# A change to a kernel

A Trainium2 kernel in raw Bass. Each change is traced through the code before it is run; then its result is given, and at the end why.

## The inputs

From the reference program:

~~~python
kernel_name = 'mk_gnn_ffn_d2_gnn_r8_d787f3'
~~~

The reference program's inputs, by name, type and shape:

~~~text
x: float32 [6250, 256]
src: int32 [106250]
dst: int32 [106250]
edge_weight: float32 [106250]
L0_ffn_Wr: float32 [256, 8]
L0_ffn_br: float32 [8]
L0_ffn_ln_g: float32 [8, 256]
L0_ffn_ln_b: float32 [8, 256]
L0_ffn_W1: float32 [8, 256, 1024]
L0_ffn_b1: float32 [8, 1024]
L0_ffn_W2: float32 [8, 1024, 256]
L0_ffn_b2: float32 [8, 256]
L1_gnn_W1: float32 [256, 256]
L1_gnn_b1: float32 [256]
L1_gnn_W2: float32 [256, 256]
L1_gnn_b2: float32 [256]
L1_gnn_gamma: float32 [256]
L1_gnn_beta: float32 [256]
L1_ffn_attention_mask: float32 [8, 1, 1, 512]
L1_ffn_wr: float32 [256, 1]
L1_ffn_br: float32 [1]
L1_ffn_w1: float32 [256, 1024]
L1_ffn_b1: float32 [1024]
L1_ffn_w2: float32 [1024, 256]
L1_ffn_b2: float32 [256]
~~~

## The kernel

This version passes the check below. Parts that the changes do not touch are left out, as marked.

~~~python
from contextlib import ExitStack
import concourse.bass as bass
from concourse import mybir
P = 128
ALU = mybir.AluOpType
ACT = mybir.ActivationFunctionType
F32 = mybir.dt.float32
BF16 = mybir.dt.bfloat16
I32 = mybir.dt.int32
I16 = mybir.dt.int16
AX = mybir.AxisListType
FAR = 1.0e6
EPS = 1.0e-5
IN_RANGE = "computed on the chip from counts, within its range for any input"
class Chain:
    def __init__(self, engine, sem):
        self.engine, self.sem, self.n, self.loop, self.k = engine, sem, 0, None, 0
    def __call__(self, instruction):
# ... lines 19 to 22 left out
        else:
            self.k += 1
            it, first, per = self.loop
            self.engine.wait_ge(self.sem, (it - first) * per + (self.n + self.k))
# ... lines 27 to 33 left out
def gnn_program(nc, x, src, dst, edge_weight, Wr, br, ln_g, ln_b, W1, b1, W2, b2,
                gW1, gb1, gW2, gb2, gamma, beta, fwr, fbr, fw1, fb1, fw2, fb2, out):
    N, D = x.shape
    E = src.shape[0]
    NE, H = W1.shape[0], W1.shape[2]
    T = -(-N // P)
    LAST = N - (T - 1) * P
    KC = D // P
    HC = H // P
    NBLK = -(-E // P)
    TAIL = E - (NBLK - 1) * P
    U = 16
# ... lines 46 to 49 left out
    NIT = -(-NIS // P)
    NIP = NIT * P
    W = D + 2
    EP = 125
    EC = E // EP
    assert EP * EC == E and EP < P
# ... lines 56 to 63 stand in the diff
    FPAD = T * P + P
    with ExitStack() as ctx:
# ... lines 66 to 71 left out
        raw = dram("edges_as_given", [NBLK, 3, P], I32)
        rec = dram("edge_blocks", [NBLK, 3, P], I32)
# ... lines 74 to 79 left out
        WORK = 4900
        SMALL = 2260
        reg_a = sb("reg_a", [P, NE * KC * H])
        reg_b = sb("reg_b", [P, NE * HC * D])
        tables = sb("tables", [P, 6 * NIP])
        work = sb("work", [P, WORK])
        small = sb("small", [P, SMALL])
        IOTA = sb("iota", [P, P])
        IDENT = sb("ident", [P, P])
        ONES = sb("ones", [P, P])
        TRI = sb("tri", [P, P])
        TRIB = sb("trib", [P, 2, P], BF16)
        PT = sb("param_t", [P, P])
        WRS = sb("wrs", [P, KC, NE])
        B2B = sb("b2_rows", [P, NE * D])
        BRB = sb("brb", [P, NE + 1])
        rows = sb("rows", [1, 3, NIP], I16)
# ... lines 97 to 109 stand in the diff
        RF = ta[:, NIP:NIP + NIT * 2 * P].rearrange("p (k a j) -> p k a j", k=NIT, a=2)
        CD = work[:, 0:NIP]
        DREL = tables[:, 0:NIP]
        WT = tables[:, NIP:2 * NIP]
        SRCI = tables[:, 2 * NIP:3 * NIP].bitcast(I32)
        SB = tables[:, 3 * NIP:4 * NIP]
        OUT_OF = tables[:, 4 * NIP:5 * NIP]
        CS = tables[:, 5 * NIP:6 * NIP]
        fw1s = tables[:, 0:KC * H].rearrange("p (c h) -> p c h", c=KC)
        fw2s = tables[:, KC * H:KC * H + HC * D].rearrange("p (c d) -> p c d", c=HC)
        ROW_D, ROW_SA, ROW_SB = range(3)
        def carve(start, *sizes):
            views, at = [], start
            for n in sizes:
                views.append(work[:, at:at + n])
                at += n
            assert at <= WORK
            return views
# ... lines 128 to 135 left out
        XR, XT, ZB = carve(0, 2 * CH * D, 2 * D, 2 * D)
        XR = XR.rearrange("p (s t d) -> p s t d", s=2, d=D)
        XT = XT.rearrange("p (s c n) -> p s c n", s=2, c=KC)
        ZB = ZB.rearrange("p (s d) -> p s d", s=2)
        TE = T * NE
        LG, PR, EQ, OHB, TOT, INC, TI = carve(0, TE, TE, TE, 2 * TE, 2 * TE, 2 * TE, 4 * T)
        A_OH = work[:, 0:4 * P]
        B_OH, C_OH = work[:, 3 * TE:3 * TE + 8 * NT], work[:, 3 * TE + 8 * NT:3 * TE + 12 * NT]
        assert 4 * P <= 2 * TE and 12 * NT <= 4 * TE
# ... lines 145 to 149 left out
        PR3, EQ3, LG3 = (a_.rearrange("p (t e) -> p t e", e=NE) for a_ in (PR, EQ, LG))
        OH1, OH2 = (OHB[:, k * TE:(k + 1) * TE].rearrange("p (t e) -> p t e", e=NE) for k in range(2))
# ... lines 152 to 163 stand in the diff
        GB1B, GB2B, GAMB, BETB, FB2B, FWRB = (tb[:, 2 * KC * D + k * D:2 * KC * D + (k + 1) * D] for k in range(6))
        FBR = BRB[:, NE:NE + 1]
        gate_t, gidx_t, sidx_t = (slot_t[:, k * (NT + 2):(k + 1) * (NT + 2)] for k in range(3))
        gidx_t, sidx_t = gidx_t.bitcast(I32), sidx_t.bitcast(I32)
# ... lines 168 to 171 left out
        BOH = sm(4 * 26).bitcast(BF16).rearrange("p (s n) -> p s n", s=4)
        STG, PIDX = sm(U).bitcast(I32), sm(U).bitcast(I32)
# ... lines 174 to 176 left out
        MV = sm(4 * T).rearrange("p (s t k) -> p s t k", s=2, k=2)
        MV6 = sm(2 * 6 * CH).rearrange("p (s t k) -> p s t k", s=2, k=6)
        SQ, RS, NB = (sm(2 * T).rearrange("p (s t) -> p s t", s=2) for _ in range(3))
        DO, DI, T1 = sm(T), sm(T), sm(T)
        EPSC, ZEROC, PCOL = sm(1), sm(1), sm(1)
# ... lines 182 to 188 left out
        VAL = sm(T)
        WV = sm(T)
        RM, PK = sm(T), sm(2 * T).rearrange("p (s t) -> p s t", s=2)
        DESC, TOFF, TLN, PB = (sm(NE) for _ in range(4))
        TLI = sm(NE).bitcast(I32)
# ... lines 194 to 199 left out
        ps = [ctx.enter_context(nc.psum_tensor(f"bank{k}", [P, 512], F32)) for k in range(8)]
        sems = {}
        def z(name):
            if name not in sems:
                sems[name] = ctx.enter_context(nc.semaphore(name))
            return sems[name]
# ... lines 206 to 209 left out
        def load_offsets(engine, row, i, most, n=4):
# ... lines 211 to 218 left out
        PE_, DVE_, SP_, ACT_ = (mybir.EngineType.PE, mybir.EngineType.DVE, mybir.EngineType.SP,
                                mybir.EngineType.Activation)
        block = ctx.enter_context(nc.Block())
        NORMS = dict(ln0=("a", 0), ln1=("a", 1), ln3=("a", 2), ln5=("a", 3), ln2=("b", 0), ln4=("b", 1))
        def norms(tag, what, c=0):
            which, before = NORMS[tag]
# ... lines 225 to 229 left out
        def rows_out(k, before, n=None):
# ... lines 231 to 234 left out
        CONST = 7
# ... lines 236 to 240 left out
        MOE = dict(tag="moe", tiles=NT, tiles_before=0, bias=4 * NE, gelu=ACT.Gelu, table=xn2_t, target=x2_t)
        FFN = dict(tag="ffn", tiles=NFT, tiles_before=NT, bias=4 * NE + NE * HC, gelu=ACT.Gelu_apprx_tanh, table=xn4_t, target=out)
        TILES_BEFORE = dict(rt=0, c1=T, c2=2 * T)
        BEFORE = dict(p1=NI, p2=2 * NI)
        def expert(engine, j):
            return nc.values_load_multi_w_load_instructions(
                etab[0:1, bass.ds(j, 1)], engines=[engine], min_val=0, max_val=NE - 1,
                skip_runtime_bounds_check_because=IN_RANGE)[1][0]
        def per_node(a_, n=NE):
            return a_.rearrange("p (t o) -> p t o", o=1).to_broadcast([P, a_.shape[1], n])
        def per_column(a_, n):
            return a_.rearrange("p (o d) -> p o d", o=1).to_broadcast([P, n, a_.shape[1]])
# ... lines 253 to 267 left out
        def _(sp):
# ... lines 269 to 277 left out
            sp.dma_start(X[0:LAST, T - 1, :], x[(T - 1) * P:N, :]).then_inc(z(f"x_in{NCH - 1}"), 16)
# ... lines 279 to 288 left out
            for a in (ln_g.rearrange("e (c p) -> (e c) p", p=P), ln_b.rearrange("e (c p) -> (e c) p", p=P),
                      b1.rearrange("e (c p) -> (e c) p", p=P), fb1.rearrange("(c p) -> c p", p=P)):
                sp.dma_start(PT[r:r + a.shape[0], :], a).then_inc(z("par_in"), 16)
                r += a.shape[0]
            sp.dma_start(WRS[:, :, :], Wr.rearrange("(c p) e -> p c e", p=P)).then_inc(z("par_in"), 16)
            sp.dma_start(B2B[:], row1(b2.rearrange("e d -> (e d)"), NE * D)).then_inc(z("par_in"), 16)
            sp.dma_start(BRB[:, 0:NE], row1(br, NE)).then_inc(z("par_in"), 16)
            sp.dma_start(FBR, row1(fbr, 1)).then_inc(z("par_in"), 16)
            message_loads(sp, SP_, 0)
# ... lines 298 to 302 left out
                    sp.wait_ge(*norms("ln2", "norm", c - 2))
                    sp.dma_start(nodes(xn2_t, c - 3), XR[:, (c - 3) % 2, :, :]).then_inc(z(f"rows_out{(c - 3) % 2}"), 16)
# ... lines 305 to 316 stand in the diff
                sp.dma_start(X[:, c * CH:(c + 1) * CH, :], nodes(x2_t, c)).then_inc(z(f"x_in{c}"), 16)
            for l, a in enumerate((gW1, gW2)):
# ... lines 319 to 330 left out
            sp.dma_start(fw1s[:, :, :], fw1.rearrange("(c p) h -> p c h", p=P)).then_inc(z("fw_in"), 16)
            sp.dma_start(fw2s[:, :, :], fw2.rearrange("(c p) d -> p c d", p=P)).then_inc(z("fw_in"), 16)
# ... lines 333 to 338 left out
            sp.dma_start(out[(T - 1) * P:N, :], X[0:LAST, T - 1, :]).then_inc(z("sum_out"), 16)
# ... lines 340 to 342 left out
            for k in range(2):
                sp.wait_ge(z(f"net_added{k}"), 16 * ((NT + NFT) // 2))
        @block.gpsimd
        def _(pool):
            g = nc.gpsimd
            ok = dict(allow_small_or_imprecise_dtypes=True)
            g.iota(IOTA[:], [[1, P]], base=0, channel_multiplier=0, **ok).then_inc(z("const"), 1)
            g.iota(J7, [[P, NIT]], base=0, channel_multiplier=1, **ok).then_inc(z("const"), 1)
            g.iota(PCOL, [[0, 1]], base=0, channel_multiplier=1, **ok).then_inc(z("const"), 1)
            g.memset(ONES[:], 1.0).then_inc(z("const"), 1)
            g.memset(IDENT[:], 0.0).then_inc(z("const"), 1)
            pool.wait_ge(z("const"), 5)
            g.affine_select(out=IDENT[:], in_=IDENT[:], compare_op=ALU.not_equal, fill=1.0, base=0,
                            pattern=[[1, P]], channel_multiplier=-1).then_inc(z("const"), 1)
            g.affine_select(out=TRI[:], in_=ONES[:], compare_op=ALU.is_gt, fill=0.0, base=0,
                            pattern=[[1, P]], channel_multiplier=-1).then_inc(z("const"), 1)
            pool.wait_ge(z("rec_in"), 9 * 16)
            pool.wait_ge(z("disorder_set"), 1)
            with pool.If(disorder(POOL_) > 0):
# ... lines 362 to 364 left out
                with pool.Fori(0, NBLK) as b_:
                    pool.dma_start(EDGE[:, :], raw[bass.ds(b_, 1), :, :].rearrange("b a j -> j (b a)"),
                                   allow_slow_non_contiguous=True).then_inc(z("fix_in"), 16)
                    pool.wait_ge(z("fix_idx"), b_ + 1)
                    pool.sem_inc(z("turn"), 1)
                    for a_ in range(3):
                        pool.wait_ge(z("const"), CONST)
# ... lines 372 to 376 left out
                    pool.wait_ge(z("fix_in"), b_ * 64 + 80)
# ... lines 378 to 384 left out
            with pool.Fori(0, NI, U) as i0:
                for u in range(U):
                    pool.wait_ge(z("m_row"), i0 + u + 1)
                    pool.wait_ge(z("m_idx"), i0 + u + 1)
                    pool.sem_inc(z("turn"), 1)
                    pool.wait_ge(z("const"), CONST)
                    g.indirect_dma_start(msgs, bass.IndirectOffsetOnAxis(ap=PIDX[:, u:u + 1], axis=0),
                                         G[:, u, :], None, bounds_check=E - 1, oob_is_err=False
                                         ).then_inc(z(f"ring_dma{u}"), 16)
# ... lines 394 to 429 stand in the diff
                        if u % 8 == 0:
                            pool.wait_ge(z(f"{tag}_stg"), i0 + u + 8)
                        if not first:
                            pool.wait_ge(z(f"{tag}_mm"), i0 + u + 1 - U)
                        if u % 8 == 0 or not first:
                            pool.sem_inc(z("turn"), 1)
                        pool.wait_ge(z("const"), CONST)
                        g.indirect_dma_start(G[:, u, 0:D], None, table,
                                             bass.IndirectOffsetOnAxis(ap=STG[:, u:u + 1], axis=0)
# ... lines 439 to 442 left out
            def chunk(c):
                w_ = slice(c * CH, (c + 1) * CH)
                return X[:, w_, :], ACC[:, w_, 0:D]
# ... lines 446 to 450 left out
            for k in range(2):
                pool.wait_ge(*rows_out(k, 0))
# ... lines 453 to 459 stand in the diff
            gathers("p1", conv1_t)
            pool.wait_ge(z("tail_in"), 8 * 16)
            pool.wait_ge(*norms("ln3", "norm", NCH))
            g.tensor_tensor(X, X, per_column(BETB, T), ALU.add).then_inc(z("beta_in"), 1)
# ... lines 464 to 467 left out
            for c in range(NCH):
                x_, h = chunk(c)
                pool.wait_ge(*norms("ln5", "norm", c + 1))
                g.tensor_tensor(h, h, per_column(GAMB, CH), ALU.mult).then_inc(z("scaled"), 1)
# ... lines 472 to 481 left out
        def _(act):
            a = nc.scalar
            astep = Chain(act, z("a_step"))
            def ln_std(tag, c, s=0):
                act.wait_ge(*norms(tag, "var", c + 1))
                a.activation(SQ[:, s, c * CH:(c + 1) * CH], MV[:, s, c * CH:(c + 1) * CH, 1], ACT.Sqrt,
                             bias=EPSC).then_inc(norms(tag, "std")[0], 1)
            def ln_apply(tag, c, src, dst_, s=0, between=None):
                act.wait_ge(*norms(tag, "scale", c + 1))
                for i in range(CH):
                    t = c * CH + i
                    ins = a.activation(dst_(i), src(i), ACT.Identity, bias=NB[:, s, t:t + 1], scale=RS[:, s, t:t + 1])
                    if between is not None:
                        between(t)
                ins.then_inc(norms(tag, "norm")[0], 1)
# ... lines 497 to 521 left out
            with act.Fori(U, NI, U) as i0:
                message_body(i0, False)
            message_loads(act, ACT_, 1)
# ... lines 525 to 527 left out
            def scale_onehots(tag, tiles, steps, value):
                for n in range(steps):
                    s, t = n // T, n % T
                    act.wait_ge(z(f"{tag}_oh"), n + 1)
                    a.activation(B_OH[:, n % 4, 0:tiles], C_OH[:, n % 4, 0:tiles], ACT.Copy, scale=IDT[:, t:t + 1])
# ... lines 533 to 555 stand in the diff
                        if not first:
                            for u in range(h, h + 8):
                                act.wait_ge(z(f"ring_dma{u}"), i0 + BEFORE[tag])
                        a.copy(STG[:, h:h + 8], SRCI[:, bass.ds(i0 + h, 8)]).then_inc(z(f"{tag}_stg"), 8)
                body(0, True)
                with act.Fori(U, NI, U) as i0:
# ... lines 562 to 624 left out
        def _(v):
            step = Chain(v, z("v_step"))
            def ln_stats(tag, c, src_, s=0):
                if c:
                    v.wait_ge(*norms(tag, "var", c))
                for i in range(CH):
                    ins = v.bn_stats(MV6[:, s, i, :], src_(i))
                step(ins)
                for i in range(CH):
                    ins = v.bn_aggr(MV[:, s, c * CH + i, :], MV6[:, s, i, :])
                ins.then_inc(norms(tag, "var")[0], 1)
# ... lines 636 to 640 left out
            def ln_scale(tag, c, s=0, extra=None):
                w_ = slice(c * CH, (c + 1) * CH)
# ... lines 643 to 649 left out
                v.scalar_tensor_tensor(n, MV[:, s, w_, 0], -1.0, r, ALU.mult, ALU.mult).then_inc(norms(tag, "scale")[0], 1)
# ... lines 651 to 657 left out
            v.engine_nop().then_inc(z("pads_set"), 1)
# ... lines 659 to 663 left out
            v.wait_ge(z("const"), 7)
            v.tensor_copy(TRIB[:, 0, :], TRI[:])
            v.tensor_scalar(TRIB[:, 1, :], TRI[:], -1.0, 1.0, ALU.mult, ALU.add)
            v.tensor_scalar(SGN, IOTA[:, 1:T], -0.5, None, ALU.add).then_inc(z("small_set"), 1)
# ... lines 668 to 684 left out
            v.engine_nop().then_inc(z("counted_d"), 1)
# ... lines 686 to 688 left out
            v.engine_nop().then_inc(z("counted_s"), 1)
# ... lines 690 to 745 left out
            v.engine_nop().then_inc(z("blocks_set"), 1)
            step(v.tensor_copy(DISORDER, ps[0][:, T + 1:T + 2]))
            v.engine_nop().then_inc(z("disorder_set"), 1)
            with v.If(disorder(DVE_) > 0):
                fix = Chain(v, z("fix_step"))
                with v.Fori(0, NBLK) as b_:
                    fix.enter(b_, 0, 9)
                    v.wait_ge(z("fix_in"), b_ * 64 + 32)
                    v.wait_ge(z("fix_rank"), b_ * 2 + 1)
# ... lines 755 to 758 left out
                    v.wait_ge(z("fix_rank"), b_ * 2 + 2)
# ... lines 760 to 770 left out
            row_out(lambda o_, i_: v.tensor_scalar(o_, i_, float(D), None, ALU.mult).then_inc(z("row_used"), 1),
                    rows[0:1, ROW_D, :])
            to_rows(ATC)
            row_out(lambda o_, i_: v.tensor_copy(o_, i_).then_inc(z("row_used"), 1), CD)
            v.wait_ge(z("totals_s"), 1)
            attributes(ps[0][:, 52:52 + T + 1], source=True)
            v.engine_nop().then_inc(z("starts_set"), 1)
            to_rows(ATB)
            row_out(lambda o_, i_: v.tensor_scalar(o_, i_, float(D + 1), None, ALU.mult).then_inc(z("row_used"), 1),
                    rows[0:1, ROW_SA, :])
            to_rows(ATK)
            row_out(lambda o_, i_: v.tensor_copy(o_, i_).then_inc(z("row_used"), 1), rows[0:1, ROW_SB, :])
            to_rows(ATC)
            row_out(lambda o_, i_: v.tensor_copy(o_, i_).then_inc(z("row_used"), 1), CS)
            v.wait_ge(z("row_used"), 10)
            v.engine_nop().then_inc(z("rows_set"), 5)
# ... lines 787 to 817 left out
            def message_body(i0, first):
                for u in range(U):
                    i = i0 + u
                    onehots(i + 1, u + 1, not (first and u < 3))
                    if u % 8 == 0:
                        if not first:
                            for w_ in range(u, u + 8):
                                v.wait_ge(z(f"ring_dma{w_}"), i0)
                        v.tensor_copy(G[:, u:u + 8, D + 1], SRCI[:, bass.ds(i, 8)]).then_inc(z("m_src"), 8)
# ... lines 827 to 840 left out
            def s_onehots(i):
                w_ = i % U
# ... lines 843 to 845 left out
                v.tensor_tensor(rel, G[:, w_:w_ + 4, D + 1], CS[:, i:i + 4], ALU.subtract).then_inc(z("s_rel"), 4)
# ... lines 847 to 863 left out
            def inv_root(tag, r, y):
                v.engine_nop().then_inc(z(f"{tag}_y"), 1)
# ... lines 866 to 868 left out
            def invert(tag, tiles, steps):
# ... lines 870 to 878 left out
                step(v.tensor_scalar(r, ps[2][:, 0:tiles], 1.0, 0.0, ALU.subtract, ALU.max))
                step(v.tensor_copy(gidx_t[:, 0:tiles], r))
                step(v.tensor_scalar(free, ps[2][:, 0:tiles], 0.0, SC[:, 0:1], ALU.is_equal, ALU.mult))
                step(v.scalar_tensor_tensor(r, ps[2][:, 0:tiles], -1.0, free, ALU.add, ALU.add))
                step(v.tensor_copy(sidx_t[:, 0:tiles], r))
                step(v.tensor_copy(gate_t[:, 0:tiles], ps[2][:, tiles:2 * tiles]))
                v.engine_nop().then_inc(z("slots"), 1)
            def places(pos, n):
                step(v.tensor_copy(TII[:, 0, 0:n, :], pos[:, 0:n, :]))
                step(v.tensor_scalar(TII[:, 1, 0:n, :], TII[:, 0, 0:n, :], P - 1, None, ALU.bitwise_and))
# ... lines 889 to 957 stand in the diff
                                    ).then_inc(z(f"{tag}_oh"), 1)
                def body(i0):
                    for u in range(U):
                        i = i0 + u
                        if u % 4 == 0:
                            offs = load_offsets(DVE_, ROW_D, i, (T - 1) * (D + 1))
# ... lines 964 to 966 left out
                        acc = ACCf[:, bass.ds(offs[u % 4], D + 1)]
# ... lines 968 to 971 left out
                v.engine_nop().then_inc(z(f"{tag}_add"), 1)
# ... lines 973 to 999 left out
            v.engine_nop().then_inc(z("logits_set"), 1)
# ... lines 1001 to 1025 left out
            step(v.tensor_copy(EXC.rearrange(et, e=NE), ps[1][:, 0:TE].rearrange("p (t e) -> p e t", e=NE)))
            step(v.memset(EQ, 1.0))
            step(v.tensor_tensor_scan(INC[:, 0:TE], EQ, EXC, 0.0, ALU.mult, ALU.add))
# ... lines 1029 to 1041 stand in the diff
            for k, oh in enumerate((OH1, OH2)):
                step(v.tensor_tensor(oh, oh, PA, ALU.mult))
                step(v.tensor_reduce(PK[:, k, :], oh, AX.X, ALU.add))
            step(v.tensor_scalar(RM, VAL, -FAR, FAR, ALU.mult, ALU.add))
            for k in range(2):
                step(v.tensor_tensor(PK[:, k, :], PK[:, k, :], RM, ALU.add))
# ... lines 1048 to 1058 stand in the diff
                if c < NCH:
                    v.wait_ge(z(f"x_in{c}"), 16 * (2 + (c == NCH - 1)))
# ... lines 1061 to 1067 left out
            v.engine_nop().then_inc(z("conv_ready"), 1)
# ... lines 1069 to 1084 left out
            v.engine_nop().then_inc(z("conv_ready"), 1)
# ... lines 1086 to 1112 left out
            def counted(ins, n=1):
                ins.then_inc(z("cnt_set"), 1)
# ... lines 1115 to 1119 left out
            THR, SIGN, KTH, NEED = (SC[:, k:k + 1] for k in range(2, 6))
            CAND, KEEP = SC[:, 6:13], SC[:, 13:20]
# ... lines 1122 to 1127 left out
            for low, bits in SEARCH:
                n = (1 << bits) - 1
                for k in range(n):
                    ins = v.tensor_scalar(CAND[:, k:k + 1].bitcast(I32), THR.bitcast(I32), (k + 1) << low, None,
                                          ALU.bitwise_or)
                step(ins)
                for k in range(n):
                    ins = v.scalar_tensor_tensor(EQ[:, T * k:T * k + T], RM, CAND[:, k:k + 1], VAL, ALU.is_ge,
# ... lines 1136 to 1145 left out
            def prefix(n):
                v.engine_nop().then_inc(z("mark_set"), 1)
# ... lines 1148 to 1172 left out
        def _(pe):
# ... lines 1174 to 1192 left out
            pe.wait_ge(z("const"), CONST)
            totals("d", 0, "d")
            pe.wait_ge(z("disorder_set"), 1)
            with pe.If(disorder(PE_) > 0):
                pe.matmul(ps[5][:, 0:T], ONES[0:1, :], ST[0:1, 0:T], start=True, stop=False, skip_group_check=True
                          ).then_inc(z("fix_rank"), 1)
                with pe.Fori(0, NBLK) as b_:
                    pe.wait_ge(z("fix_tile"), b_ + 1)
                    pe.matmul(ps[5][:, 0:T], TRIB[:, 0, :], BOH[:, 0, 0:T], start=False, stop=False,
                              skip_group_check=True).then_inc(z("fix_rank"), 1)
                    pe.wait_ge(z("fix_idx"), b_ + 1)
# ... lines 1204 to 1211 left out
            for k in range(NIT):
# ... lines 1213 to 1215 left out
                for a_ in range(3):
                    src_ = RF[:, k, a_, :] if a_ < 2 else recs[:, k, 2, :].bitcast(F32)
                    ins = pe.transpose(ps[3 + k % 2][:, a_ * P:(a_ + 1) * P], src_, IDENT[:])
                ins.then_inc(z("rec_t"), 1)
            def transpose_oh(i, j, wait_free):
# ... lines 1221 to 1223 left out
                pe.transpose(ps[j % 2][:, 0:P], OH[:, j % 4, :], IDENT[:]).then_inc(z("m_tr"), 1)
# ... lines 1225 to 1229 left out
            def rank(i, j, which, note):
                ins = pe.matmul(ps[2][:, 0:T], TRIB[:, which, :], BOH[:, j % 4, 0:T], start=False, stop=False,
                                skip_group_check=True)
                if note:
                    ins.then_inc(z("m_rank"), 1)
# ... lines 1235 to 1266 left out
            def tile_products(tag, t, width, rhs, bank, at, between=None):
                def transposes(t_):
                    if t_ >= 2:
                        pe.wait_ge(z("tile_xt"), t_ - 1 + TILES_BEFORE[tag])
                    for c in range(KC):
                        ins = pe.transpose(ps[t_ % 2][:, c * P:(c + 1) * P], ACC[:, t_, c * P:(c + 1) * P], IDENT[:])
                    ins.then_inc(z("tile_tr"), 1)
                if t == 0:
                    transposes(0)
                if t + 1 < T:
                    if between is not None:
# ... lines 1278 to 1280 left out
                for c in range(KC):
                    ins = pe.matmul(ps[bank][:, at:at + width], XT[:, t % 2, c, :], rhs(c), start=(c == 0),
# ... lines 1283 to 1356 stand in the diff
                for n in range(steps):
                    pe.wait_ge(z(f"{tag}_scaled"), n + 1)
                    pe.matmul(ps[2][:, 0:2 * tiles], A_OH[:, n % 4, :], B_OH[:, n % 4, 0:2 * tiles], start=False,
                              stop=(n == steps - 1), skip_group_check=True).then_inc(z(f"{tag}_inv"), 1)
            def item_products(tag):
                def body(i0, first):
# ... lines 1363 to 1375 left out
            pe.transpose(ps[3][:, 0:P], PT[:], IDENT[:]).then_inc(z("par_t"), 1)
            pe.wait_ge(*norms("ln1", "norm", 1))
            for t in range(T):
                def normed(t_):
                    pe.wait_ge(*norms("ln1", "norm", t_ // CH + 1))
                tile_products("rt", t, NE, lambda c: WRS[:, c, :], 2, t * NE, normed)
            pe.wait_ge(z("choice_set"), 1)
# ... lines 1383 to 1389 stand in the diff
            item_products("p1")
            pe.wait_ge(z("tail_in"), 8 * 16)
# ... lines 1392 to 1403 left out
            for n, (_, bits) in enumerate([(0, 1)] + SEARCH + [(0, 1)]):
                pe.wait_ge(z("cnt_set"), n + 1)
                w_ = (1 << bits) - 1
                pe.matmul(ps[1][:, 0:w_], ONES[:], CNTS[:, 0:w_], start=True, stop=True).then_inc(z("cnt_sum"), 1)
# ... lines 1408 to 1434 left out
~~~

## The check

Each version is built for the chip and then run in the instruction-level simulator with its race detector on. The run must end, and the outputs must be finite and agree with the reference within bounds. A version can fail by a data race, a semaphore race, a deadlock, NaN or inf, wrong values, a read of memory that it has not written, or a refusal by the build. The simulator fills memory that was never written with NaN and refuses most reads of bytes that still belong to an earlier tile. The race detector takes semaphore waits and drains, with what follows from them, as order. Queue order serves between TensorE's matmuls and transposes, except in the row-tile case below; on another engine it does not order a compute instruction's write after an earlier compute instruction's read, whatever the distance. It also counts as data races, when nothing orders them, two engines on one PSUM bank and 32-partition quadrant, reads included; two matmuls from different row tiles of one tiling mode into one bank and quadrant; and two Pool instructions in which different Q7 cores both read or both write the same 16 partitions, the cores being counted from each operand's start partition. A wait on an engine's compute instruction covers its earlier compute instructions. Most reads of SBUF or PSUM bytes last written under another tensor's name are refused, padding included.

## Change 1, to the kernel above

~~~diff
--- before.py
+++ after.py
@@ -56,8 +56,8 @@
     CH = 7
     NCH = T // CH
     assert CH * NCH == T
-    NT = (2 * N - NE) // P + NE
-    NT += NT % 2
+    PP = 2 * P
+    NT = 2 * ((2 * N - NE) // PP + NE)
     KSEL = max(1, N // 2) - 1
     NF = -(-KSEL // P)
     FLAST = KSEL - (NF - 1) * P
@@ -97,13 +97,13 @@
         etab = sb("etab", [1, NT + 4], I32)
         slot_t = sb("slot_t", [P, 3 * (NT + 2)])
         X = reg_a[:, 0:T * D].rearrange("p (t d) -> p t d", d=D)
-        w1s = reg_a[:, :].rearrange("p (e c h) -> p e c h", e=NE, c=KC)
+        W1B = [reg_a[:, k * KC * H:(k + 1) * KC * H].rearrange("p (c h) -> p c h", c=KC) for k in range(2)]
         XNf = reg_b[:, 0:T * D]
         XN = XNf.rearrange("p (t d) -> p t d", d=D)
         ACCf = reg_b[:, 0:T * (D + 1)]
         ACC = ACCf.rearrange("p (t d) -> p t d", d=D + 1)
         w2s = reg_b[:, :].rearrange("p (e c d) -> p e c d", e=NE, c=HC)
-        w1f, w2ff = reg_a[:, :], reg_b[:, :]
+        w2ff = reg_b[:, :]
         recs = reg_b[:, T * D:T * D + NIT * 3 * P].bitcast(I32).rearrange("p (k a j) -> p k a j", k=NIT, a=3)
         ta = reg_a[:, T * D:]
         DG = ta[:, 0:NIP].rearrange("p (k n) -> p k n", n=P)
@@ -152,12 +152,11 @@
         EXC, PA = TOT[:, 0:TE], TOT[:, TE:2 * TE].rearrange("p (t e) -> p t e", e=NE)
         HILO = TI[:, 0:4 * T].rearrange("p (h s t) -> p h s t", h=2, s=2)
         TII = EQ[:, 0:4 * T].bitcast(I32).rearrange("p (h s t) -> p h s t", h=2, s=2)
-        HS, HTS, GX, XE, YT, YO, NIDX = carve(0, H, H, 2 * D, 2 * D, D, 2 * D, 4)
-        HTS = HTS.rearrange("p (c n) -> p c n", c=HC)
-        GX = GX.rearrange("p (s d) -> p s d", s=2)
-        XE = XE.rearrange("p (s c n) -> p s c n", s=2, c=KC)
-        YO = YO.rearrange("p (s d) -> p s d", s=2)
-        GIDX, SIDX = NIDX[:, 0:2].bitcast(I32), NIDX[:, 2:4].bitcast(I32)
+        HTB, GX, XE, YO, HS = carve(0, HC * PP, 2 * D, KC * PP, 2 * D, D)
+        HT = [h_.rearrange("p (c n) -> p c n", c=HC) for h_ in (HTB, tables[:, 4 * NIP:4 * NIP + HC * PP])]
+        GX = GX.rearrange("p (h d) -> p h d", h=2)
+        XE = XE.rearrange("p (c n) -> p c n", c=KC)
+        YO = YO.rearrange("p (h d) -> p h d", h=2)
         tb = reg_b[:, T * (D + 1):]
         SOH = tb[:, 0:8 * P].rearrange("p (s n) -> p s n", s=8)
         gws = tb[:, 0:2 * KC * D].rearrange("p (l c d) -> p l c d", l=2, c=KC)
@@ -305,12 +304,17 @@
             sp.dma_start(x2_t[T * P:FPAD, :], X[:, 0, :]).then_inc(z("x1_out"), 16)
             sp.wait_ge(z("x1_out"), 16 * (NCH + 1))
             sp.wait_ge(*norms("ln1", "norm", NCH))
-            for e in range(NE):
-                sp.dma_start(w1s[:, e, :, :], W1[e].rearrange("(c p) h -> p c h", p=P)).then_inc(z("w1_in"), 16)
             sp.wait_ge(z("tile_mm"), T)
             sp.wait_ge(*norms("ln2", "norm", NCH))
             for e in range(NE):
                 sp.dma_start(w2s[:, e, :, :], W2[e].rearrange("(c p) d -> p c d", p=P)).then_inc(z("w2_in"), 16)
+            sp.wait_ge(z("experts_set"), 1)
+            for j in range(NT // 2):
+                e = expert(SP_, j)
+                if j >= 2:
+                    sp.wait_ge(z("net_mm1"), (j - 1) * HC)
+                sp.dma_start(W1B[j % 2], W1[bass.ds(e, 1), :, :].rearrange("o (c p) h -> p (o c) h", p=P)
+                             ).then_inc(z(f"w1_in{j % 2}"), 16)
             for k in range(2):
                 sp.wait_ge(z(f"net_added{k}"), 16 * (NT // 2))
             for c in range(NCH):
@@ -394,36 +398,29 @@
             pool.wait_ge(z("m_mm"), NI)
             g.memset(ACCf[:, ACC_CUT:], 0.0).then_inc(z("acc_zero"), 1)
             def network(tag, tiles, tiles_before, table, target, **_):
-                def gather(j, s, dynamic=True):
-                    pool.wait_ge(z("net_gidx"), j + 1 + tiles_before)
-                    if dynamic:
-                        pool.wait_ge(z("net_tr"), j - 1 + tiles_before)
-                        pool.sem_inc(z("turn"), 1)
-                    pool.wait_ge(z("const"), CONST)
-                    g.indirect_dma_start(GX[:, s, :], None, table,
-                                         bass.IndirectOffsetOnAxis(ap=GIDX[:, s:s + 1], axis=0)
-                                         ).then_inc(z(f"net_in{s}"), 16)
-                def scatter(j, s, last):
-                    pool.wait_ge(z("net_out"), j + 1 + tiles_before)
-                    if last is not None:
-                        pool.wait_ge(z(f"net_added{1 - s}"), last + tiles_before * 8)
-                    pool.sem_inc(z("turn"), 1)
-                    pool.wait_ge(z("const"), CONST)
-                    g.indirect_dma_start(target, bass.IndirectOffsetOnAxis(ap=SIDX[:, s:s + 1], axis=0),
-                                         YO[:, s, :], None, compute_op=ALU.add).then_inc(z(f"net_added{s}"), 16)
-                gather(0, 0, False)
-                gather(1, 1, False)
-                gather(2, 0)
-                gather(3, 1)
-                scatter(0, 0, None)
-                with pool.Fori(1, tiles - 4, 2) as j0:
-                    gather(j0 + 3, 0)
-                    scatter(j0, 1, j0 * 8 + 8)
-                    gather(j0 + 4, 1)
-                    scatter(j0 + 1, 0, j0 * 8 + 8)
-                scatter(tiles - 3, 1, (tiles - 2) * 8)
-                scatter(tiles - 2, 0, (tiles - 2) * 8)
-                scatter(tiles - 1, 1, tiles * 8)
+                pairs, before = tiles // 2, tiles_before // 2
+                def gather(j):
+                    if j:
+                        pool.wait_ge(z("net_tr"), j + before)
+                    for h in range(2):
+                        g.indirect_dma_start(GX[:, h, :], None, table,
+                                             bass.IndirectOffsetOnAxis(ap=gidx_t[:, 2 * j + h:2 * j + h + 1], axis=0)
+                                             ).then_inc(z(f"net_in{h}"), 16)
+                def scatter(j):
+                    for h in range(2):
+                        pool.wait_ge(z("net_out"), 2 * (j + before) + h + 1)
+                        if j or h:
+                            pool.wait_ge(z(f"net_added{1 - h}"), 16 * (j + before + h))
+                        g.indirect_dma_start(target, bass.IndirectOffsetOnAxis(
+                            ap=sidx_t[:, 2 * j + h:2 * j + h + 1], axis=0),
+                            YO[:, h, :], None, compute_op=ALU.add).then_inc(z(f"net_added{h}"), 16)
+                pool.wait_ge(z("slots"), 1 + (tag == "ffn"))
+                for j in range(min(3, pairs)):
+                    gather(j)
+                for j in range(pairs):
+                    if j + 3 < pairs:
+                        gather(j + 3)
+                    scatter(j)
             def gathers(tag, table):
                 def body(i0, first):
                     for u in range(U):
@@ -453,7 +450,7 @@
             network(**MOE)
             for k in range(2):
                 pool.wait_ge(z(f"net_added{k}"), 16 * (NT // 2))
-            pool.wait_ge(z("net_mm2"), NT)
+            pool.wait_ge(z("net_mm2"), NT // 2)
             g.memset(ACCf, 0.0).then_inc(z("acc1_zero"), 1)
             for k in range(2):
                 pool.wait_ge(*rows_out(k, 1))
@@ -533,23 +530,17 @@
                     a.activation(B_OH[:, n % 4, tiles:2 * tiles], C_OH[:, n % 4, 0:tiles], ACT.Copy, scale=value(s, t)
                                  ).then_inc(z(f"{tag}_scaled"), 1)
             def network(tag, tiles, tiles_before, bias, gelu, **_):
-                def hidden(j, e, first):
-                    act.wait_ge(z("net_htr"), j + 1 + tiles_before)
-                    if not first:
-                        act.wait_ge(z("net_mm2"), j + tiles_before)
+                pairs, before = tiles // 2, tiles_before // 2
+                act.wait_ge(z("slots"), 1 + (tag == "ffn"))
+                for j in range(pairs):
+                    e = expert(ACT_, j) if tag == "moe" else None
+                    if j >= 2:
+                        act.wait_ge(z("net_mm2"), j - 1 + before)
                     for k in range(HC):
                         col = bias + k if e is None else e * HC + (bias + k)
-                        ins = a.activation(HTS[:, k, :], ps[3 + k // 4][:, k % 4 * P:(k % 4 + 1) * P], gelu,
-                                           bias=PT[:, bass.ds(col, 1)])
-                    ins.then_inc(z("net_gelu"), 1)
-                def e_(j):
-                    return expert(ACT_, j) if tag == "moe" else None
-                act.wait_ge(z("slots"), 1 + (tag == "ffn"))
-                hidden(0, e_(0), True)
-                hidden(1, e_(1), False)
-                with act.Fori(2, tiles, 2) as j0:
-                    for s in range(2):
-                        hidden(j0 + s, e_(j0 + s), False)
+                        act.wait_ge(z("net_mm1"), (j + before) * HC + k + 1)
+                        a.activation(HT[j % 2][:, k, :], ps[1 + k % 4][:, k // 4 * PP:(k // 4 + 1) * PP], gelu,
+                                     bias=PT[:, bass.ds(col, 1)]).then_inc(z("net_gelu"), 1)
             def staging(tag):
                 def body(i0, first):
                     for h in range(0, U, 8):
@@ -889,69 +880,39 @@
                 step(v.tensor_scalar(TII[:, 0, 0:n, :], TII[:, 0, 0:n, :], 7, None, ALU.arith_shift_right))
                 step(v.tensor_copy(HILO[:, :, 0:n, :], TII[:, :, 0:n, :]))
             def network(tag, tiles, tiles_before, **_):
+                pairs, before = tiles // 2, tiles_before // 2
                 experts = tag == "moe"
-                def e_(j):
-                    return expert(DVE_, j) if experts else None
-                def stage_in(j, s, h0, first):
-                    if not first:
-                        v.wait_ge(z(f"net_in{s}"), h0 + tiles_before * 8)
-                    v.tensor_copy(GIDX[:, s:s + 1], gidx_t[:, bass.ds(j, 1)]).then_inc(z("net_gidx"), 1)
-                def normed(j, s, e):
-                    v.wait_ge(z("net_tr"), j + 1 + tiles_before)
-                    for c in range(KC):
-                        i_ = ps[0][:, c * P:(c + 1) * P]
-                        if experts:
-                            ins = v.tensor_scalar(XE[:, s, c, :], i_, PT[:, bass.ds(e * KC + c, 1)],
+                def normed(j, e):
+                    v.wait_ge(z("net_tr"), j + 1 + before)
+                    if j:
+                        v.wait_ge(z("net_mm1"), (j + before) * HC)
+                    if experts:
+                        for c in range(KC):
+                            ins = v.tensor_scalar(XE[:, c, :], ps[0][:, c * PP:(c + 1) * PP],
+                                                  PT[:, bass.ds(e * KC + c, 1)],
                                                   PT[:, bass.ds(e * KC + (NE * KC + c), 1)], ALU.mult, ALU.add)
-                        else:
-                            ins = v.tensor_copy(XE[:, s, c, :], i_)
+                    else:
+                        ins = v.tensor_copy(XE.rearrange("p c n -> p (c n)"), ps[0][:, 0:KC * PP])
                     ins.then_inc(z("net_xe"), 1)
-                def hidden(j, first):
-                    v.wait_ge(z("net_mm1"), j + 1 + tiles_before)
-                    if not first:
-                        v.wait_ge(z("net_htr"), j + tiles_before)
-                    v.tensor_copy(HS[:, 0:512], ps[1][:, 0:512])
-                    v.tensor_copy(HS[:, 512:H], ps[2][:, 0:H - 512]).then_inc(z("net_hs"), 1)
-                def result(j, s, e, h0, first):
-                    v.wait_ge(z("net_mm2"), j + 1 + tiles_before)
-                    if not first:
-                        v.wait_ge(z(f"net_added{s}"), h0 + tiles_before * 8)
-                    v.tensor_copy(SIDX[:, s:s + 1], sidx_t[:, bass.ds(j, 1)])
+                def result(j, e):
+                    v.wait_ge(z("net_mm2"), j + 1 + before)
+                    if j:
+                        for h in range(2):
+                            v.wait_ge(z(f"net_added{h}"), 16 * (j + before))
                     b_ = B2B[:, bass.ds(e * D, D)] if experts else FB2B
-                    v.tensor_tensor(YO[:, s, :], ps[5 + s][:, 0:D], b_, ALU.add).then_inc(z("net_y"), 1)
-                    v.wait_ge(z("net_y"), j + 1 + tiles_before)
-                    v.tensor_scalar(YO[:, s, :], YO[:, s, :], gate_t[:, bass.ds(j, 1)], None, ALU.mult
-                                    ).then_inc(z("net_out"), 1)
-                stage_in(0, 0, 0, True)
-                stage_in(1, 1, 0, True)
-                normed(0, 0, e_(0))
-                hidden(0, True)
-                normed(1, 1, e_(1))
-                stage_in(2, 0, 16, False)
-                hidden(1, False)
-                normed(2, 0, e_(2))
-                stage_in(3, 1, 16, False)
-                result(0, 0, e_(0), 0, True)
-                def pair(j0, first):
-                    h0 = j0 * 8
-                    hidden(j0, False)
-                    normed(j0 + 1, 1, e_(j0 + 1))
-                    stage_in(j0 + 2, 0, h0 + 16, False)
-                    result(j0 - 1, 1, e_(j0 - 1), None if first else h0 - 16, first)
-                    hidden(j0 + 1, False)
-                    normed(j0 + 2, 0, e_(j0 + 2))
-                    stage_in(j0 + 3, 1, h0 + 16, False)
-                    result(j0, 0, e_(j0), h0, False)
-                pair(2, True)
-                with v.Fori(4, tiles - 2, 2) as j0:
-                    pair(j0, False)
-                j0, h0 = tiles - 2, (tiles - 2) * 8
-                hidden(j0, False)
-                normed(j0 + 1, 1, e_(j0 + 1))
-                result(j0 - 1, 1, e_(j0 - 1), h0 - 16, False)
-                hidden(j0 + 1, False)
-                result(j0, 0, e_(j0), h0, False)
-                result(j0 + 1, 1, e_(j0 + 1), h0, False)
+                    v.tensor_tensor(YO, ps[5 + j % 2][:, :].rearrange("p (h d) -> p h d", h=2), per_column(b_, 2),
+                                    ALU.add).then_inc(z("net_y"), 1)
+                    v.wait_ge(z("net_y"), j + 1 + before)
+                    for h in range(2):
+                        v.tensor_scalar(YO[:, h, :], YO[:, h, :], gate_t[:, 2 * j + h:2 * j + h + 1], None, ALU.mult
+                                        ).then_inc(z("net_out"), 1)
+                es = {}
+                for j in range(pairs + 2):
+                    if j < pairs:
+                        es[j] = expert(DVE_, j) if experts else None
+                        normed(j, es[j])
+                    if j >= 2:
+                        result(j - 2, es.pop(j - 2))
             def item_sums(tag):
                 def onehot(i, j):
                     v.tensor_scalar(OH[:, j % 4, :], IOTA[:], DREL[:, bass.ds(i, 1)], None, ALU.is_equal
@@ -1029,13 +990,13 @@
             step(v.tensor_tensor(EXC, INC[:, 0:TE], EXC, ALU.subtract))
             end, start = INC[:, 0:TE].rearrange(et, e=NE)[:, :, T - 1], EXC.rearrange(et, e=NE)[:, :, 0]
             step(v.tensor_tensor(TLN, end, start, ALU.subtract))
-            step(v.tensor_scalar(TLN, TLN, float(P - 1), None, ALU.add))
+            step(v.tensor_scalar(TLN, TLN, float(PP - 1), None, ALU.add))
             step(v.tensor_copy(TLI, TLN))
-            step(v.tensor_scalar(TLI, TLI, 7, None, ALU.arith_shift_right))
+            step(v.tensor_scalar(TLI, TLI, 8, None, ALU.arith_shift_right))
             step(v.tensor_copy(TLN, TLI))
             step(v.tensor_tensor_scan(TOFF, ONES[:, 0:NE], TLN, 0.0, ALU.mult, ALU.add))
             step(v.tensor_tensor(TOFF, TOFF, TLN, ALU.subtract))
-            step(v.scalar_tensor_tensor(PB, TOFF, float(P), start, ALU.mult, ALU.subtract))
+            step(v.scalar_tensor_tensor(PB, TOFF, float(PP), start, ALU.mult, ALU.subtract))
             r3 = ps[0][:, 0:TE].rearrange("p (t e) -> p t e", e=NE)
             step(v.tensor_tensor(PA, r3, EXC.rearrange("p (e t) -> p t e", e=NE), ALU.add))
             step(v.tensor_tensor(PA, PA, per_column(PB, T), ALU.add))
@@ -1048,11 +1009,12 @@
             step(v.tensor_scalar(IDT, IOTA[:, 0:T], float(P), PCOL, ALU.mult, ALU.add))
             step(v.tensor_scalar(IDT, IDT, 1.0, None, ALU.add))
             places(PK, 2)
-            ef = work[:, 0:NT]
-            step(v.tensor_scalar(ef, IOTA[:, 0:NT], TOFF[:, 1:2], None, ALU.is_ge))
+            ef = work[:, 0:NT // 2]
+            step(v.tensor_scalar(ef, IOTA[:, 0:NT // 2], TOFF[:, 1:2], None, ALU.is_ge))
             for e in range(2, NE):
-                step(v.scalar_tensor_tensor(ef, IOTA[:, 0:NT], TOFF[:, e:e + 1], ef, ALU.is_ge, ALU.add))
-            step(v.tensor_copy(etab[0:1, 0:NT], ef[0:1, :]))
+                step(v.scalar_tensor_tensor(ef, IOTA[:, 0:NT // 2], TOFF[:, e:e + 1], ef, ALU.is_ge, ALU.add))
+            step(v.tensor_copy(etab[0:1, 0:NT // 2], ef[0:1, :]))
+            v.engine_nop().then_inc(z("experts_set"), 1)
             invert("moe", NT, 2 * T)
             network(**MOE)
             for c in range(NCH + 1):
@@ -1283,74 +1245,51 @@
                                     stop=(c == KC - 1))
                 ins.then_inc(z("tile_mm"), 1)
             def network(tag, tiles, tiles_before, **_):
+                pairs, before = tiles // 2, tiles_before // 2
                 experts = tag == "moe"
-                def e_(j):
-                    return expert(PE_, j) if experts else None
-                def transposes(j, s, h0, first):
-                    pe.wait_ge(z(f"net_in{s}"), h0 + tiles_before * 8)
-                    if not first:
-                        pe.wait_ge(z("net_xe"), j + tiles_before)
-                    for c in range(KC):
-                        ins = pe.transpose(ps[0][:, c * P:(c + 1) * P], GX[:, s, c * P:(c + 1) * P], IDENT[:])
+                def transposes(j):
+                    for h in range(2):
+                        pe.wait_ge(z(f"net_in{h}"), 16 * (j + 1 + before))
+                    if j:
+                        pe.wait_ge(z("net_xe"), j + before)
+                    for h in range(2):
+                        for c in range(KC):
+                            ins = pe.transpose(ps[0][:, c * PP + h * P:c * PP + (h + 1) * P],
+                                               GX[:, h, c * P:(c + 1) * P], IDENT[:])
                     ins.then_inc(z("net_tr"), 1)
-                def product1(j, s, e, first):
-                    pe.wait_ge(z("net_xe"), j + 1 + tiles_before)
-                    if not first:
-                        pe.wait_ge(z("net_hs"), j + tiles_before)
-                    for h in range(0, H, 512):
+                def product1(j):
+                    pe.wait_ge(z("net_xe"), j + 1 + before)
+                    if experts:
+                        pe.wait_ge(z(f"w1_in{j % 2}"), 16 * (j // 2 + 1))
+                    for k in range(HC):
+                        if j:
+                            pe.wait_ge(z("net_gelu"), (j - 1 + before) * HC + k + 1)
                         for c in range(KC):
-                            w_ = (w1f[:, bass.ds(e * (KC * H) + (c * H + h), 512)] if experts
-                                  else fw1s[:, c, h:h + 512])
-                            ins = pe.matmul(ps[1 + h // 512][:, :], XE[:, s, c, :], w_, start=(c == 0),
-                                            stop=(c == KC - 1))
-                    ins.then_inc(z("net_mm1"), 1)
-                def product2(j, s, e, first):
-                    pe.wait_ge(z("net_gelu"), j + 1 + tiles_before)
-                    if not first:
-                        pe.wait_ge(z("net_y"), j - 1 + tiles_before)
-                    for k in range(HC):
-                        w_ = w2ff[:, bass.ds(e * (HC * D) + k * D, D)] if experts else fw2s[:, k, :]
-                        ins = pe.matmul(ps[5 + s][:, 0:D], HTS[:, k, :], w_, start=(k == 0), stop=(k == HC - 1))
+                            w_ = (W1B[j % 2] if experts else fw1s)[:, c, k * P:(k + 1) * P]
+                            ins = pe.matmul(ps[1 + k % 4][:, k // 4 * PP:(k // 4 + 1) * PP], w_, XE[:, c, :],
+                                            start=(c == 0), stop=(c == KC - 1))
+                        ins.then_inc(z("net_mm1"), 1)
+                def product2(j, e):
+                    pe.wait_ge(z("net_gelu"), (j + 1 + before) * HC)
+                    if j >= 2:
+                        pe.wait_ge(z("net_y"), j - 1 + before)
+                    for h in range(2):
+                        for k in range(HC):
+                            w_ = w2ff[:, bass.ds(e * (HC * D) + k * D, D)] if experts else fw2s[:, k, :]
+                            ins = pe.matmul(ps[5 + j % 2][:, h * D:(h + 1) * D], HT[j % 2][:, k, h * P:(h + 1) * P], w_,
+                                            start=(k == 0), stop=(k == HC - 1))
                     ins.then_inc(z("net_mm2"), 1)
-                def hidden_t(j, first):
-                    pe.wait_ge(z("net_hs"), j + 1 + tiles_before)
-                    if not first:
-                        pe.wait_ge(z("net_gelu"), j + tiles_before)
-                    for k in range(HC):
-                        ins = pe.transpose(ps[3 + k // 4][:, k % 4 * P:(k % 4 + 1) * P], HS[:, k * P:(k + 1) * P],
-                                           IDENT[:])
-                    ins.then_inc(z("net_htr"), 1)
                 pe.wait_ge(z("slots"), 1 + (not experts))
-                transposes(0, 0, 16, True)
-                product1(0, 0, e_(0), True)
-                transposes(1, 1, 16, False)
-                hidden_t(0, True)
-                product1(1, 1, e_(1), False)
-                transposes(2, 0, 32, False)
-                product2(0, 0, e_(0), True)
-                hidden_t(1, False)
-                def pair(j0, first):
-                    h0 = j0 * 8
-                    product1(j0, 0, e_(j0), False)
-                    transposes(j0 + 1, 1, h0 + 16, False)
-                    product2(j0 - 1, 1, e_(j0 - 1), first)
-                    hidden_t(j0, False)
-                    product1(j0 + 1, 1, e_(j0 + 1), False)
-                    transposes(j0 + 2, 0, h0 + 32, False)
-                    product2(j0, 0, e_(j0), False)
-                    hidden_t(j0 + 1, False)
-                pair(2, True)
-                with pe.Fori(4, tiles - 2, 2) as j0:
-                    pair(j0, False)
-                j0, h0 = tiles - 2, (tiles - 2) * 8
-                product1(j0, 0, e_(j0), False)
-                transposes(j0 + 1, 1, h0 + 16, False)
-                product2(j0 - 1, 1, e_(j0 - 1), False)
-                hidden_t(j0, False)
-                product1(j0 + 1, 1, e_(j0 + 1), False)
-                product2(j0, 0, e_(j0), False)
-                hidden_t(j0 + 1, False)
-                product2(j0 + 1, 1, e_(j0 + 1), False)
+                es = {}
+                transposes(0)
+                for j in range(pairs + 1):
+                    if j < pairs:
+                        es[j] = expert(PE_, j) if experts else None
+                        product1(j)
+                    if j + 1 < pairs:
+                        transposes(j + 1)
+                    if j:
+                        product2(j - 1, es.pop(j - 1))
             def inversion(tag, tiles, steps):
                 pe.matmul(ps[2][:, 0:2 * tiles], ONES[0:1, :], ZERO[0:1, 0:2 * tiles], start=True, stop=False,
                           skip_group_check=True).then_inc(z(f"{tag}_inv"), 1)
@@ -1383,7 +1322,6 @@
             pe.matmul(ps[0][:, 0:TE], TRI[:], LG, start=True, stop=True)
             pe.matmul(ps[1][:, 0:TE], ONES[:], LG, start=True, stop=True).then_inc(z("choice_rank"), 1)
             inversion("moe", NT, 2 * T)
-            pe.wait_ge(z("w1_in"), 16 * NE)
             pe.wait_ge(z("w2_in"), 16 * NE)
             network(**MOE)
             pe.wait_ge(z("conv_ready"), 1)
~~~

### Trace

1. Diff in order.
 - NT becomes `2 * ((2 * N - NE) // PP + NE)`, with PP = 256.
 - `w1s` (all of reg_a) is replaced by two W1 slots, `W1B`.
 - The work carve becomes HTB, GX, XE, YO, HS. HT[1] lies in `tables` from 4*NIP.
 - SP streams one W1 per pair into the `W1B` slots, counted on `w1_in0` and `w1_in1`.
 - Pool gathers and scatters pairs straight from `gidx_t` and `sidx_t`.
 - The end wait becomes net_mm2 >= NT // 2.
 - ACT runs gelu per 128 hidden rows from banks 1 to 4.
 - DVE normalises pairs from bank 0 and forms results from bank 5 or 6.
 - The offset arithmetic goes to 256. `ef` and `etab` have NT//2 entries, and `experts_set` is new.
 - PE computes the hidden product already transposed into banks 1 to 4. The `hidden_t` transposes are removed, and the whole-W1 wait goes.

2. Sizes. The old `HS[:, 0:512]` and `HS[:, 512:H]` give H > 512. The old `ps[3 + k // 4]` with two banks and the new `k // 4 * PP` in a 512-word bank allow HC at most 8. So HC lies in 5..8. `YO` added from a full bank viewed as `(h d)`, h=2, gives D = 256 and KC = 2. Bank 0 then holds KC*PP = 512 words, exactly a bank. H = 1024, HC = 8 fits every print. The carve is 2048+512+512+512+256 = 3840 words, under WORK = 4900.

3. Does HT[1] fit? It takes tables[4*NIP : 4*NIP+2048] out of 6*NIP, so NIP >= 1024 is needed. The same bound keeps it off `fw2s`, which ends at word 4096. NIP comes from NIS, whose lines are left out. The question stays open as a risk and supports no finding.

4. Expert packing. `TLN + 255`, shift 8, and `PB = TOFF * 256 - start` agree with pairs. The bound on pairs is (2N-NE)//256 + NE = NT//2. `etab` is filled for NT//2 entries from slice [0:1]. `experts_set` follows a chained step, so the copy has landed before SP reads it. The slot index shift in `places` stays 7, giving tiles of 128, two to a pair. These agree.

5. W1 stream. Load j >= 2 waits `net_mm1 >= (j - 1) * HC`. At j=2 that is 8, all of product1(0), which read slot 0. At j=3 it is 16, product1(1), slot 1. PE waits `16 * (j // 2 + 1)`: 16 for j=0,1 and 32 for j=2. Load j+2 is issued only after product1(j) has passed the full count, so one load per semaphore is in flight. X is reloaded after both net_added totals, which follow every product. The stream is ordered.

6. GX and XE. `gather(j)` waits net_tr >= j, so transposes(j-1) have read GX. `transposes(j)` waits net_in0 and net_in1 >= 16*(j+1) and net_xe >= j, so bank 0 has been read. `normed(j)` waits net_tr >= j+1 and net_mm1 >= j*HC, so XE is free. Trips 0, 1 and a middle 20 (320 then 336 on net_in) agree. The FFN adds `before` everywhere, and its first trip follows the second `slots` increment.

7. Deadlock. Pool issues gathers 0, 1, 2, then gather(3) before scatter(0). gather(3) needs net_tr >= 3, from transposes(2), which PE runs after product1(1) and before product2(0). transposes(2) needs net_xe >= 2, from normed(1), which DVE issues before any result. scatter(0) then needs result(0), issued after normed(2); normed(2) needs net_tr 3 and net_mm1 16. product1(1) needs gelu of pair 0, which needs only net_mm1. For general j, result(j-1) needs scatter(j-2), which Pool issues before gather(j+2). There is no cycle, and the last trips only drop gathers.

8. Results. Product2(j) writes bank 5 + j%2 and for j >= 2 waits net_y >= j-1, so bank 5 has been read by result(0) before pair 2. YO is rewritten after net_added >= 16*j on both. The scatters wait on each other alternately: scatter(j, h=1) waits net_added0 >= 16*(j+1), and h=0 waits net_added1 >= 16*j. Accumulations into one target are therefore serial. ACT writes HT[j%2] for j >= 2 after net_mm2 >= j-1, product2(j-2) done. All close.

9. Banks 1 to 4, pair 0. PE: `for k in range(HC): if j: pe.wait_ge(...)`, then matmuls into `ps[1 + k % 4][:, k // 4 * PP:...]`, incrementing net_mm1 after each k. With j=0 there is no wait on net_gelu at all. k=0 writes bank 1, columns 0..255, and brings net_mm1 to 1. ACT then passes `net_mm1 >= 0*HC + 0 + 1` and reads bank 1, columns 0..255. PE meanwhile goes on with k=1, 2, 3 in banks 2 to 4, and k=4 goes to bank 1, columns 256..511. Does anything hold k=4 until gelu k=0 has finished? Between them PE has no wait at all for j=0. The columns are disjoint, but the bank and all four quadrants are the same.

10. Pair 1 and later. Before k=0, PE waits net_gelu >= (j-1)*8 + 1: only k=0 of the previous pair has been read. ACT may still be reading that pair's k=4 in bank 1 as PE writes bank 1. Before k=4 the wait is (j-1)*8 + 5, which still says nothing about gelu(j, 0) in bank 1. So the waits protect the columns and not the bank, on middle pair 20 as on the last. The Trainium skill's page "PSUM — Partial Sum Buffer" says TensorE writing and ScalarE reading one bank and quadrant at once collide even at disjoint columns, and asks for guards by bank and quadrant.

11. Can another path order them? DVE's net_xe for pair 0 precedes the product, and the W1 and GX waits do not depend on ACT's gelu of that pair. ACT's read waits for net_mm1 = 1, not 5, so it is not after k=4 either. The old code used banks 1 and 2 for product1 and 3 and 4 for the transposes, with net_hs and net_gelu covering all of a tile; those waits went with the removed blocks.

12. Weighing. The bank conflict of PE's k=4 write and ACT's k=0 read is unordered on every pair, from the first, and needs only HC > 4, which the old code shows. A build refusal through the unseen NIP is the rival. The forecast is a data race reported on PSUM bank 1 in the first MoE pair.

Verdict before the run: it fails with a data race (chance of passing: 5 in 100).

### Result

The version failed with a data race.

~~~text
PsumBankConflict: PSUM bank conflict (core 0): Activation READ(bank1) and the earlier PE WRITE(bank1) both use PSUM bank 1, partitions 0-31, and nothing orders them: the earlier instruction is PE instruction #4799 and engine Activation is only synchronized with PE instructions through #4791.
Prior Instruction I-29466 :  PE Matmult out=[dt.float32@bank1_set+256:[[512, 128], [1, 256]]] in=[dt.float32@work_set+2816:[[4900, 128], [1, 256]], dt.float32@reg_a_set+1536:[[16384, 128], [1, 128]]] start_tensor_calc=False stop_tensor_calc=True tile_size=(128, 128) tile_position=(0, 0)  update:S[net_mm1]++1
Current Instruction I-8362 : ACT Activation out=[dt.float32@work_set:[[4900, 128], [1, 256]]] in=[dt.float32@bank1_set:[[512, 128], [1, 256]], dt.float32@param_t_set:R[Activation_tmp_8360][[128, 128], [1, 1]], 1, 0] func=ActivationFunctionType.Gelu  update:S[net_gelu]++1
~~~

## Trying a fix

Step 9 found this; step 10 has its later-pair form. PE #4799, writing bank1_set+256, is k=4; Activation's read from column 0 is k=0, synchronized only through #4791. A repair must make each product wait for the gelu of that bank's previous product.

~~~diff
--- before.py
+++ after.py
@@ -1263,6 +1263,6 @@
                         pe.wait_ge(z(f"w1_in{j % 2}"), 16 * (j // 2 + 1))
                     for k in range(HC):
-                        if j:
-                            pe.wait_ge(z("net_gelu"), (j - 1 + before) * HC + k + 1)
+                        if j or k >= 4:
+                            pe.wait_ge(z("net_gelu"), (j + before) * HC + k - 3)
                         for c in range(KC):
                             w_ = (W1B[j % 2] if experts else fw1s)[:, c, k * P:(k + 1) * P]
~~~

With HC = 8, product k=4 now waits for gelu k=0 of its pair, and the next pair's k=0 for gelu k=4. A cycle is the new risk: gelu of pair j needs product2(j-2), but PE issues that before product1(j), so none closes. The FFN counts include before. What remains is a fault hidden behind the first, likely in the reuse of tables for HT[1], whose other uses are partly left out. Chance of passing: 80 in 100.

The patched version passed the check.

The pass confirms that bank order sufficed in the simulator; the patched version was not run on a chip. It cures the fault: with HC = 8 each wait names the block that last used the bank. Given up is the overlap of a product with the gelu of the block before it in its bank, within a pair and from one pair to the next. "must make each product wait" is too strong: for k=4, holding ACT's k=0 read until both products are done would also serve.

## Why change 1 failed

The deciding rule is the Trainium skill's PSUM page: two engines on one bank and quadrant at the same time collide, disjoint columns included. Before the change, DVE's copy waited for a whole tile's `net_mm1` and the next product for `net_hs`; ACT and `hidden_t` had the same through `net_htr` and `net_gelu`. On a chip, the page reports an error status and mostly wrong reads when such accesses overlap, so harm is real if the timing meets.

The trace in hindsight. Steps 9 and 10 decided it: the missing wait at pair 0 and, for later pairs, waits that cover columns but not the bank. Step 3 left NIP open because its lines are left out; the failing version reached the simulator and the patched version passed with the same `tables` slice, so the space suffices. The later-pair conflict of step 10 is not in the message, which names a product and a gelu of one pair; it follows from the printed waits.

To carry over. When a change packs two blocks into one PSUM bank that two engines use, check that the waits on the two sides together order every access of one engine to that bank and quadrant against every access of the other, not only those to the same columns.
